# A change to a kernel

A Trainium2 kernel in Tile for eight cores. Each change is traced through the code before it is run; then its result is given, and at the end why.

## The inputs

From the reference program:

~~~python
kernel_name = 'mk_decoder_postln_d1_seqx_r8_822bce'
~~~

The reference program's inputs, by name, type and shape, before any split over the cores:

~~~text
x: bfloat16 [4, 256, 256]
ctx_1024: bfloat16 [4, 256, 128]
L0_attn_wq: bfloat16 [256, 256]
L0_attn_wk: bfloat16 [256, 64]
L0_attn_wv: bfloat16 [256, 64]
L0_attn_wo: bfloat16 [256, 256]
L0_xattn_Wq: bfloat16 [128, 128]
L0_xattn_bq: bfloat16 [128]
L0_xattn_Wk: bfloat16 [128, 128]
L0_xattn_bk: bfloat16 [128]
L0_ffn_Wr: bfloat16 [8, 256]
L0_ffn_Wg: bfloat16 [8, 176, 256]
L0_ffn_Wu: bfloat16 [8, 176, 256]
L0_ffn_Wd: bfloat16 [8, 256, 176]
L0_ffn_Wsg: bfloat16 [352, 256]
L0_ffn_Wsu: bfloat16 [352, 256]
L0_ffn_Wsd: bfloat16 [256, 352]
~~~

## The kernel

This version passes the check below.

~~~python
import numpy as np
import concourse.bass as bass
from concourse import mybir
F32 = mybir.dt.float32
BF = mybir.dt.bfloat16
FH = mybir.dt.float16
ALU = mybir.AluOpType
ACTF = mybir.ActivationFunctionType
AX = mybir.AxisListType
ALL = ("core_a", "core_b", "hbm")
PAIR = ("core_a", "core_b")
def input_shard_spec():
    return {
        "x": (PAIR, None, None),
        "ctx_1024": (PAIR, None, None),
        "L0_ffn_Wg": (ALL, None, None),
        "L0_ffn_Wu": (ALL, None, None),
        "L0_ffn_Wd": (ALL, None, None),
        "L0_ffn_Wsg": (ALL, None),
        "L0_ffn_Wsu": (ALL, None),
        "L0_ffn_Wsd": (None, ALL),
    }
def _constants():
    ident = np.eye(128, dtype=np.float32)
    bf_bits = (ident.view(np.uint32) >> 16).astype(np.uint16)
    fh_bits = ident.astype(np.float16).view(np.uint16)
    rmask = np.zeros((128, 4), np.float32)
    p = np.arange(128)
    rmask[p, (p // 8) % 4] = 1.0
    rm_bits = (rmask.view(np.uint32) >> 16).astype(np.uint16)
    masks = _masks().transpose(1, 0, 2).reshape(128, 256)
    return np.concatenate([bf_bits, rm_bits, masks, fh_bits], axis=1)
def _masks():
    out = np.zeros((2, 128, 2, 64), np.float32)
    key, i = np.arange(128)[:, None], np.arange(64)[None, :]
    for h in range(2):
        out[h, :, 0] = key <= 64 * h + i
        out[h, :, 1] = 128 + key <= 64 * (3 - h) + i
    return (out.view(np.uint32) >> 16).astype(np.uint16).reshape(2, 128, 128)
def kernel(tc, ins, outs):
    nc = tc.nc
    with (
        tc.sbuf_pool(name="sb", bufs=1) as sb,
        tc.psum_pool(name="ps", bufs=1) as ps,
        tc.manual_schedule(),
    ):
        _body(tc, nc, sb, ps, ins, outs[0])
def _body(tc, nc, sb, ps, ins, out):
    pid = nc.vector.partition_id()
    half = pid % 2
    cst_d = nc.inline_tensor(_constants(), name="cst")
    def big():
        return ps.tile([128, 2, 512], F32, name="big", bufs=2)
    def pa(shape, dt=F32):
        return ps.tile(shape, dt, name="pa", bufs=2)
    def rot(shape, dt=F32):
        return ps.tile(shape, dt, name="rot", bufs=2)
    cst = sb.tile([128, 516], mybir.dt.uint16, name="cst")
    idb = cst[:, 0:128].bitcast(BF)
    rmask = cst[:, 128:132].bitcast(BF)
    mtab = cst[:, 132:388].bitcast(BF).rearrange("p (h n) -> p h n", h=2)
    idh = cst[:, 388:516].bitcast(FH)
    xn = sb.tile([128, 2, 256], BF, name="xn")
    wk = sb.tile([128, 2, 64], BF, name="wk")
    wq = sb.tile([128, 2, 256], BF, name="wq")
    wv = sb.tile([128, 2, 64], BF, name="wv")
    gun = sb.tile([110, 2, 2, 256], BF, name="gun")
    dn = sb.tile([128, 2, 2, 110], BF, name="dn")
    ctx = sb.tile([128, 2, 128], BF, name="ctx")
    xw = sb.tile([128, 2, 128], BF, name="xw")
    xb = sb.tile([128, 2], BF, name="xb")
    wo = sb.tile([128, 2, 256], BF, name="wo")
    wr = sb.tile([8, 256], BF, name="wr")
    nc.sync.dma_start(out=cst[:, 0:132], in_=cst_d[:, 0:132])
    nc.scalar.dma_start(out=xn[:], in_=ins["x"][0].rearrange("(t p) d -> p t d", p=128))
    nc.sync.dma_start(out=wk[:], in_=ins["L0_attn_wk"][:, :].rearrange("(c p) n -> p c n", p=128))
    nc.scalar.dma_start(out=wq[:], in_=ins["L0_attn_wq"][:, :].rearrange("(c p) n -> p c n", p=128))
    nc.sync.dma_start(out=ctx[:], in_=ins["ctx_1024"][0].rearrange("(t p) c -> p t c", p=128))
    nc.scalar.preload_act_table(ACTF.Exp)
    nc.sync.dma_start(out=xw[:, 0], in_=ins["L0_xattn_Wq"][:, :])
    nc.sync.dma_start(out=xw[:, 1], in_=ins["L0_xattn_Wk"][:, :])
    nc.sync.dma_start(out=cst[:, 132:516], in_=cst_d[:, 132:516])
    for u, (we, ws) in enumerate((("L0_ffn_Wg", "L0_ffn_Wsg"), ("L0_ffn_Wu", "L0_ffn_Wsu"))):
        nc.sync.dma_start(out=gun[0:88, u], in_=ins[we][0].rearrange("(j p) d -> p j d", p=88))
        nc.gpsimd.dma_start(out=gun[88:110, u], in_=ins[ws][:, :].rearrange("(j p) d -> p j d", p=22))
    nc.gpsimd.dma_start(out=xb[:, 0:1], in_=ins["L0_xattn_bq"][:].unsqueeze(1))
    nc.gpsimd.dma_start(out=xb[:, 1:2], in_=ins["L0_xattn_bk"][:].unsqueeze(1))
    nc.sync.dma_start(out=wv[:], in_=ins["L0_attn_wv"][:, :].rearrange("(c p) n -> p c n", p=128))
    for c in range(2):
        nc.sync.dma_start(out=dn[:, c, :, 0:88], in_=ins["L0_ffn_Wd"][0, c * 128:(c + 1) * 128, :].rearrange("p (j f) -> p j f", j=2))
        nc.gpsimd.dma_start(out=dn[:, c, :, 88:110], in_=ins["L0_ffn_Wsd"][c * 128:(c + 1) * 128, :].rearrange("p (j f) -> p j f", j=2))
    for s in range(2):
        nc.sync.dma_start(out=wo[64 * s:64 * s + 64], in_=ins["L0_attn_wo"][128 * s:128 * s + 128, :].rearrange("(c p) n -> p c n", p=64))
    nc.gpsimd.dma_start(out=wr[:], in_=ins["L0_ffn_Wr"][:, :])
    vaug = sb.tile([128, 2, 8, 9], BF, name="vaug")
    p0 = sb.tile([128, 8, 4, 128], BF, name="p0")
    p1 = sb.tile([128, 8, 4, 128], BF, name="p1")
    jk = sb.tile([128, 512], BF, name="jk")
    nc.vector.memset(jk[:], 0.0)
    mhalf = sb.tile([128, 1], F32, name="mhalf")
    nc.vector.memset(mhalf[:], -0.5)
    nc.vector.memset(vaug[:], 1.0)
    nc.vector.memset(p1[:, :, :, 0:64], 0.0)
    def warm(dst, n):
        for _ in range(n):
            nc.tensor.matmul(dst, lhsT=jk[:, 0:128], rhs=jk[:], start=True, stop=True)
    xT = sb.tile([128, 2, 256], BF, name="xT")
    xTq = sb.tile([128, 2, 128], BF, name="xTq")
    warm(big()[:, 0], 4)
    xt_ps = [pa([128, 256], BF) for _ in range(2)]
    for c in range(2):
        for t in range(2):
            nc.tensor.transpose(xt_ps[c][:, t * 128:(t + 1) * 128], xn[:, t, c * 128:(c + 1) * 128], idb)
    wkd = sb.tile([128, 2, 8, 4, 8], BF, name="wkd")
    rmf = sb.tile([128, 4, 128], BF, name="rmf")
    msk = sb.tile([128, 2, 64], BF, name="msk")
    nc.vector.tensor_copy(rmf[:], rmask.unsqueeze(2).to_broadcast([128, 4, 128]))
    for c in range(2):
        nc.vector.tensor_copy(wkd[:, c], wk[:, c].rearrange("p (g d) -> p g d", d=8).unsqueeze(2).to_broadcast([128, 8, 4, 8]))
    nc.scalar.copy(xT[:, 0], xt_ps[0][:])
    nc.vector.tensor_copy(xT[:, 1], xt_ps[1][:])
    nc.vector.tensor_copy(xTq[:, :, 0:64], xT[:, :, bass.ds(half * 64, 64)])
    nc.vector.tensor_copy(xTq[:, :, 64:128], xT[:, :, bass.ds(192 - half * 64, 64)])
    kT = sb.tile([128, 2, 256], BF, name="kT")
    qT = sb.tile([128, 2, 128], BF, name="qT")
    qx = sb.tile([128, 2, 4, 128], BF, name="qx")
    k_ps = [rot([128, 256]) for _ in range(2)]
    q_ps = [big() for _ in range(2)]
    for t in range(2):
        for c in range(2):
            nc.tensor.matmul(k_ps[t][:], lhsT=wkd[:, c, 4 * t:4 * t + 4].rearrange("p g r d -> p (g r d)"), rhs=xT[:, c], start=c == 0, stop=c == 1)
        for c in range(2):
            nc.tensor.matmul(q_ps[t][:, 0, 0:128], lhsT=wq[:, c, t * 128:(t + 1) * 128], rhs=xTq[:, c], start=c == 0, stop=c == 1)
        nc.scalar.copy(kT[:, t], k_ps[t][:])
        nc.vector.tensor_copy(qT[:, t], q_ps[t][:, 0, 0:128])
        nc.vector.tensor_tensor(qx[:, t], qT[:, t:t + 1].to_broadcast([128, 4, 128]), rmf[:], ALU.mult)
    scale = 1.0 / np.sqrt(8.0)
    def s0(ga):
        s = big()
        for i in range(2):
            g = ga + i
            t, b = g // 4, 32 * (g % 4)
            nc.tensor.matmul(s[:, i], lhsT=kT[b:b + 32, t, 0:128], rhs=qx[b:b + 32, t].rearrange("p r q -> p (r q)"), start=True, stop=True)
        return s
    def e0(s, ga):
        nc.scalar.activation(p0[:, ga:ga + 2].rearrange("p g r q -> p (g r q)"), s[:].rearrange("p g n -> p (g n)"), ACTF.Exp, scale=scale)
    def m0(ga):
        dst = p0[:, ga:ga + 2, :, 0:64].rearrange("p g r q -> p (g r) q")
        nc.vector.tensor_tensor(dst, dst, msk[:, 0:1].to_broadcast([128, 8, 64]), ALU.mult)
    def s1(ga):
        s = big()
        for i in range(2):
            for t in range(2):
                b = 32 * ((ga + i) % 4)
                nc.tensor.matmul(s[:, i, t * 256:(t + 1) * 256], lhsT=kT[b:b + 32, t, 128:256], rhs=qx[b:b + 32, t, :, 64:128], start=True, stop=True)
        return s
    def e1(s, ga, i):
        dst = p1[:, ga + i:ga + i + 5:4, :, 64:128]
        nc.scalar.activation(dst, s[:, i].rearrange("p (t r q) -> p t r q", t=2, r=4), ACTF.Exp, scale=scale)
    def m1(ga, i, eng):
        for t in range(2):
            g = ga + i + 4 * t
            eng.tensor_tensor(p1[:, g, :, 64:128], p1[:, g, :, 64:128], msk[:, 1:2].to_broadcast([128, 4, 64]), ALU.mult)
    po = {}
    begun = set()
    def pv(g, kt):
        c = (g % 4) // 2
        src = p1 if kt else p0
        for r in range(4):
            slot = ((g // 4) * 2 + g % 2) * 4 + r
            nc.tensor.matmul(po[c][:, slot, :], lhsT=src[:, g, r, :], rhs=vaug[:, kt, g, :], start=c not in begun, stop=True, skip_group_check=True)
            begun.add(c)
    sA = s0(0)
    e0(sA, 0)
    ct_ps = rot([128, 4, 128], BF)
    for t in range(2):
        nc.tensor.transpose(ct_ps[:, t], ctx[:, t], idb)
    for t in range(2):
        nc.tensor.transpose(ct_ps[:, 2 + t], xw[:, t], idb)
    cT = sb.tile([128, 4, 128], BF, name="cT")
    nc.vector.tensor_copy(cT[:], ct_ps[:])
    sB = s0(4)
    e0(sB, 4)
    qk = sb.tile([128, 2, 256], F32, name="qk")
    qk_ps = [rot([128, 256]), pa([128, 256])]
    nc.vector.tensor_copy(msk[:].rearrange("p s q -> p (s q)"), mtab[:, bass.ds(half, 1)].rearrange("p o n -> p (o n)"))
    for i in range(2):
        nc.tensor.matmul(qk_ps[i][:], lhsT=cT[:, 2 + i], rhs=cT[:, 0:2].rearrange("p t n -> p (t n)"), start=True, stop=True)
        nc.vector.tensor_scalar(qk[:, i], qk_ps[i][:], xb[:, i:i + 1], None, ALU.add)
    wmg = sb.tile([128, 880], BF, name="wmg")
    wmd = sb.tile([110, 512], BF, name="wmd")
    wag = sb.tile([128, 8, 880], BF, name="wag")
    wad = sb.tile([110, 8, 512], BF, name="wad")
    gu_ps = pa([128, 2, 2, 2, 110], BF)
    for c in range(2):
        for u in range(2):
            for j in range(2):
                nc.tensor.transpose(gu_ps[:, c, u, j], gun[:, u, j, c * 128:(c + 1) * 128], idb[0:110, 0:110])
    nc.vector.tensor_copy(wmg[:], gu_ps[:].rearrange("p c u j f -> p (c u j f)"))
    sC = s1(0)
    e1(sC, 0, 0)
    e1(sC, 0, 1)
    en_ps = rot([128, 2, 256])
    for m in range(2):
        nc.tensor.matmul(en_ps[:, m], lhsT=qk[:, 0, m * 128:(m + 1) * 128], rhs=qk[:, 1], start=True, stop=True)
    sD = s0(2)
    e0(sD, 2)
    nmax = sb.tile([128, 2], F32, name="nmax")
    nc.vector.tensor_reduce(nmax[:], en_ps[:], AX.X, ALU.max, negate=True)
    ex = sb.tile([128, 2, 256], F32, name="ex")
    esum = sb.tile([128, 2], F32, name="esum")
    att = sb.tile([128, 2, 256], FH, name="att")
    for m in range(2):
        nc.scalar.activation(ex[:, m], en_ps[:, m], ACTF.Exp, bias=nmax[:, m:m + 1], accum_out=esum[:, m:m + 1])
    v_ps = rot([128, 2, 64])
    for t in range(2):
        for c in range(2):
            nc.tensor.matmul(v_ps[:, t], lhsT=xT[:, c, t * 128:(t + 1) * 128], rhs=wv[:, c], start=c == 0, stop=c == 1)
    nc.vector.tensor_copy(vaug[:, :, :, 0:8], v_ps[:].rearrange("p t (g d) -> p t g d", d=8))
    m0(0)
    m0(4)
    d_ps = pa([110, 2, 256], BF)
    for j in range(2):
        for c in range(2):
            nc.tensor.transpose(d_ps[:, j, c * 128:(c + 1) * 128], dn[:, c, j], idb)
    nc.vector.tensor_copy(wmd[:], d_ps[:].rearrange("p j d -> p (j d)"))
    with tc.collective(replica_groups=[list(range(8))], shared_outs=[wag[:], wad[:]], sems=2) as cc:
        inc = cc.remote_dma_broadcast_einops(wag[:], wmg[:], remote_sem=cc.sems[0], repeat="R p f -> S p R f")
        cc.wait_inc(cc.sems[0], inc, acquire=[wag[:]])
        cen = sb.tile([128, 2, 256], FH, name="cen")
        nc.gpsimd.memset(cen[:], -1.0 / 256)
        for t in range(2):
            nc.gpsimd.tensor_tensor(cen[:, t, t * 128:(t + 1) * 128], cen[:, t, t * 128:(t + 1) * 128], idh, ALU.add)
        inc = cc.remote_dma_broadcast_einops(wad[:], wmd[:], remote_sem=cc.sems[1], repeat="R p f -> S p R f")
        cc.wait_inc(cc.sems[1], inc, acquire=[wad[:]])
    wg_all = wag[:].rearrange("p r (c u j f) -> p r c u j f", c=2, u=2, j=2)
    wd_all = wad[:].rearrange("p r (j d) -> p r j d", j=2)
    m1(0, 0, nc.gpsimd)
    m1(0, 1, nc.gpsimd)
    sE = s0(6)
    e0(sE, 6)
    woT = sb.tile([128, 2, 256], BF, name="woT")
    wot_ps = rot([128, 2, 256], BF)
    for d in range(2):
        for c in range(2):
            nc.tensor.transpose(wot_ps[:, d, c * 128:(c + 1) * 128], wo[:, c, d * 128:(d + 1) * 128], idb)
    erec = sb.tile([128, 2], F32, name="erec")
    nc.vector.reciprocal(erec[:], esum[:])
    for m in range(2):
        nc.vector.tensor_scalar(att[:, m], ex[:, m], erec[:, m:m + 1], None, ALU.mult)
    nc.vector.tensor_copy(woT[:], wot_ps[:])
    po[0] = pa([128, 16, 9])
    po[1] = pa([128, 16, 9])
    for g in (0, 1, 4, 5):
        pv(g, 0)
    attc = sb.tile([128, 2, 256], FH, name="attc")
    at_ps = [rot([128, 256]) for _ in range(2)]
    for n in range(2):
        nc.tensor.matmul(at_ps[n][:], lhsT=idh, rhs=cen[:, n], start=True, stop=False)
        for m in range(2):
            nc.tensor.matmul(at_ps[n][:], lhsT=att[:, m, n * 128:(n + 1) * 128], rhs=cen[:, m], start=False, stop=m == 1)
    m0(2)
    sF = s1(2)
    e1(sF, 2, 0)
    e1(sF, 2, 1)
    nc.scalar.preload_act_table(ACTF.Silu)
    for n in range(2):
        nc.vector.tensor_copy(attc[:, n], at_ps[n][:])
    for g in (0, 4, 1, 5):
        pv(g, 1)
    m2_ps = rot([128, 2, 256])
    for c in range(2):
        for d in range(2):
            nc.tensor.matmul(m2_ps[:, c], lhsT=woT[:, d, c * 128:(c + 1) * 128], rhs=attc[:, d], start=d == 0, stop=d == 1)
    m0(6)
    y = sb.tile([128, 2, 16, 8], FH, name="y")
    rec = sb.tile([128, 2, 16], F32, name="rec")
    yT = sb.tile([128, 2, 128], FH, name="yT")
    m2 = sb.tile([128, 2, 256], FH, name="m2")
    def norm(c):
        nc.vector.reciprocal(rec[:, c], po[c][:, :, 8])
        nc.vector.tensor_tensor(y[:, c], po[c][:, :, 0:8], rec[:, c].unsqueeze(2).to_broadcast([128, 16, 8]), ALU.mult)
    def ytr(c):
        yt_ps = pa([128, 128], FH)
        nc.tensor.transpose(yt_ps[:], y[:, c].rearrange("p h d -> p (h d)"), idh)
        return yt_ps
    norm(0)
    nc.vector.tensor_copy(m2[:], m2_ps[:])
    m1(2, 0, nc.vector)
    m1(2, 1, nc.vector)
    for g in (2, 3, 6, 7):
        pv(g, 0)
    r2t_ps = rot([128, 2, 128])
    for m in range(2):
        for c in range(2):
            nc.tensor.matmul(r2t_ps[:, m], lhsT=attc[:, c, m * 128:(m + 1) * 128], rhs=xTq[:, c], start=m + c == 0, stop=False, skip_group_check=True)
    r12_ps = rot([128, 2, 256])
    for c in range(2):
        nc.tensor.matmul(r12_ps[:, 1], lhsT=xTq[:, c], rhs=attc[:, c], start=c == 0, stop=False, skip_group_check=True)
        nc.tensor.matmul(r12_ps[:, 0, c * 128:(c + 1) * 128], lhsT=xTq[:, c], rhs=idb, start=False, stop=False, skip_group_check=True)
    yt0 = ytr(0)
    nc.scalar.copy(yT[:, 0], yt0[:])
    for g in (2, 6, 3, 7):
        pv(g, 1)
    norm(1)
    def rmm(c):
        last = c == 1
        for m in range(2):
            nc.tensor.matmul(r2t_ps[:, m], lhsT=m2[:, c, m * 128:(m + 1) * 128], rhs=yT[:, c], start=False, stop=last, skip_group_check=True)
        nc.tensor.matmul(r12_ps[:, 0], lhsT=yT[:, c], rhs=wo[:, c], start=False, stop=last, skip_group_check=True)
        nc.tensor.matmul(r12_ps[:, 1], lhsT=yT[:, c], rhs=m2[:, c], start=False, stop=last, skip_group_check=True)
    rmm(0)
    yt1 = ytr(1)
    nc.vector.tensor_copy(yT[:, 1], yt1[:])
    rmm(1)
    wrT = sb.tile([128, 2, 8], BF, name="wrT")
    wrt_ps = pa([128, 2, 8], BF)
    for c in range(2):
        nc.tensor.transpose(wrt_ps[:, c], wr[:, c * 128:(c + 1) * 128], idb[0:8, 0:8])
    x2T = sb.tile([128, 2, 128], FH, name="x2T")
    nc.vector.tensor_copy(x2T[:].rearrange("p c q -> p (c q)"), r2t_ps[:].rearrange("p c q -> p (c q)"))
    nc.vector.tensor_copy(wrT[:], wrt_ps[:])
    sq = sb.tile([128, 256], BF, name="sq")
    var2 = sb.tile([128, 1], F32, name="var2")
    st = sb.tile([128, 6], F32, name="st")
    mv = sb.tile([128, 2], F32, name="mv")
    v2 = sb.tile([128, 1], F32, name="v2")
    e1v = sb.tile([128, 1], F32, name="e1v")
    rstd = sb.tile([128, 1], F32, name="rstd")
    nc.vector.bn_stats(st[:], r12_ps[:, 0])
    nc.scalar.activation(sq[:], r12_ps[:, 1], ACTF.Square, scale=1.0 / 16, accum_out=var2[:])
    nc.vector.bn_aggr(mv[:], st[:])
    nc.vector.tensor_scalar(e1v[:], mv[:, 1:2], 1e-5, 1e-5, ALU.add, ALU.mult)
    nc.gpsimd.tensor_tensor(v2[:], var2[:], e1v[:], ALU.add)
    nc.gpsimd.tensor_tensor(rstd[:], v2[:], mhalf[:], ALU.pow)
    sg = sb.tile([128, 10, 176], BF, name="sg")
    hh = sb.tile([128, 8, 2, 110], BF, name="hh")
    hrj = hh[:].rearrange("p r j f -> p (r j) f")
    x2 = sb.tile([128, 256], FH, name="x2")
    wts = sb.tile([128, 8], F32, name="wts")
    def gate(s, i, e):
        if e < 8:
            for c in range(2):
                nc.tensor.matmul(s[:, i, 0:352], lhsT=x2T[:, c], rhs=wg_all[:, e, c, :, :, 0:88], start=c == 0, stop=c == 1)
        else:
            for u in range(2):
                for c in range(2):
                    nc.tensor.matmul(s[:, i, 176 * u:176 * u + 176], lhsT=x2T[:, c], rhs=wg_all[:, 4 * (e - 8):4 * (e - 8) + 4, c, u, :, 88:110],
                                     start=c == 0, stop=c == 1)
    def act(s, n):
        nc.scalar.activation(sg[:, 2 * n:2 * n + 2], s[:, :, 0:176], ACTF.Silu, scale=rstd[:])
    def glu(s, n, pair):
        for i, e in enumerate(pair):
            if e < 8:
                nc.vector.scalar_tensor_tensor(hh[:, e, :, 0:88], sg[:, 2 * n + i].rearrange("p (j f) -> p j f", j=2), wts[:, e:e + 1],
                                               s[:, i, 176:352].rearrange("p (j f) -> p j f", j=2), ALU.mult, ALU.mult)
            else:
                nc.vector.scalar_tensor_tensor(hrj[:, 8 * (e - 8):8 * (e - 8) + 8, 88:110], sg[:, 2 * n + i].rearrange("p (j f) -> p j f", f=22), rstd[:],
                                               s[:, i, 176:352].rearrange("p (j f) -> p j f", f=22), ALU.mult, ALU.mult)
    hts = {}
    def tr(r0):
        ht_ps = rot([110, 4, 128], BF)
        for i in range(2):
            for j in range(2):
                nc.tensor.transpose(ht_ps[:, 2 * i + j], hh[:, r0 + i, j], idb)
        hts[r0] = ht_ps
    hT = sb.tile([110, 8, 2, 128], BF, name="hT")
    def cp(r0, eng):
        eng(hT[:, r0:r0 + 2].rearrange("p r j q -> p (r j) q"), hts[r0][:])
    def down(r0):
        for i in range(2):
            for j in range(2):
                nc.tensor.matmul(dn_ps[:], lhsT=hT[:, r0 + i, j], rhs=wd_all[:, r0 + i, j], start=False, stop=(r0 + i == 7 and j == 1))
    pairs = ((8, 9), (0, 1), (2, 3), (4, 5), (6, 7))
    ss = {}
    def gates(n):
        ss[n] = big()
        for i, e in enumerate(pairs[n]):
            gate(ss[n], i, e)
    gates(0)
    lg_ps = pa([128, 8])
    for c in range(2):
        nc.tensor.matmul(lg_ps[:], lhsT=x2T[:, c], rhs=wrT[:, c], start=c == 0, stop=c == 1)
    gates(1)
    top = sb.tile([128, 8], F32, name="top")
    nc.vector.max(top[:], lg_ps[:])
    dif = sb.tile([128, 8], F32, name="dif")
    nc.vector.tensor_scalar(dif[:], lg_ps[:], top[:, 0:1], 0.5, ALU.subtract, ALU.mult)
    sel = sb.tile([128, 8], F32, name="sel")
    nc.vector.tensor_scalar(sel[:], lg_ps[:], top[:, 1:2], None, ALU.is_ge)
    th = sb.tile([128, 8], F32, name="th")
    nc.scalar.activation(th[:], dif[:], ACTF.Tanh, scale=rstd[:])
    act(ss[0], 0)
    selr = sb.tile([128, 8], F32, name="selr")
    nc.vector.tensor_scalar(selr[:], sel[:], rstd[:], None, ALU.mult)
    den = sb.tile([128, 8], F32, name="den")
    nc.vector.tensor_scalar(den[:], th[:], -1.0, 1.0, ALU.mult, ALU.add)
    nc.vector.reciprocal(den[:], den[:])
    ee = sb.tile([128, 8], F32, name="ee")
    ssum = sb.tile([128, 1], F32, name="ssum")
    nc.vector.scalar_tensor_tensor(ee[:], th[:], 1.0, den[:], ALU.add, ALU.mult, accum_out=ssum[:])
    nc.vector.reciprocal(ssum[:], ssum[:])
    nc.vector.scalar_tensor_tensor(wts[:], ee[:], ssum[:], selr[:], ALU.mult, ALU.mult)
    glu(ss[0], 0, pairs[0])
    act(ss[1], 1)
    glu(ss[1], 1, pairs[1])
    nc.scalar.activation(x2[:], r12_ps[:, 1], ACTF.Copy, scale=rstd[:])
    dn_ps = pa([128, 256])
    for n in range(2, 5):
        gates(n)
        act(ss[n], n)
        if n == 2:
            nc.tensor.matmul(dn_ps[:], lhsT=idh, rhs=x2[:], start=True, stop=False)
        tr(2 * n - 4)
        glu(ss[n], n, pairs[n])
        cp(2 * n - 4, nc.scalar.copy)
        if n > 2:
            down(2 * n - 6)
    tr(6)
    down(4)
    cp(6, nc.vector.tensor_copy)
    down(6)
    st3 = sb.tile([128, 6], F32, name="st3")
    mv3 = sb.tile([128, 2], F32, name="mv3")
    nc.vector.bn_stats(st3[:], dn_ps[:])
    nc.vector.bn_aggr(mv3[:], st3[:])
    v3 = sb.tile([128, 1], F32, name="v3")
    rs3 = sb.tile([128, 1], F32, name="rs3")
    nc.gpsimd.tensor_scalar(v3[:], mv3[:, 1:2], 1e-5, None, ALU.add)
    nc.gpsimd.tensor_tensor(rs3[:], v3[:], mhalf[:], ALU.pow)
    res = sb.tile([128, 256], BF, name="res")
    nc.vector.tensor_scalar(res[:], dn_ps[:], mv3[:, 0:1], rs3[:], ALU.subtract, ALU.mult)
    every = sb.tile([128, 8, 256], BF, name="every")
    with tc.collective(replica_groups=[list(range(8))], shared_outs=[every[:]], sems=1) as cc:
        (recv,) = cc.sems
        inc = cc.remote_dma_broadcast_einops(every[:], res[:], remote_sem=recv, repeat="R p f -> S p R f")
        cc.wait_inc(recv, inc, acquire=[every[:]])
    ev = every[:].rearrange("p (b h) d -> p b h d", h=2)
    nc.scalar.dma_start(out=out[:, 64:192, :].rearrange("b p d -> p b d"), in_=ev[:, :, 1])
    ob = out[:, :, :].rearrange("b (k p) d -> p b k d", p=64)
    nc.sync.dma_start(out=ob[:, :, 0], in_=ev[0:64, :, 0])
    nc.sync.dma_start(out=ob[:, :, 3], in_=ev[64:128, :, 0])
~~~

## The check

Each version is built for the chip and then run in the instruction-level simulator with its race detector on. The run must end, and the outputs must be finite and agree with the reference within bounds. A version can fail by a data race, a semaphore race, a deadlock, NaN or inf, wrong values, a read of memory that it has not written, or a refusal by the build. The simulator fills memory that was never written with NaN and refuses most reads of bytes that still belong to an earlier tile. Tile gives a tile its slot at its first write; tiles of one tag take their slots in the order in which the code first writes them, while other ready work may be reordered; a deadlock over slots is found when the kernel is built.

## Change 1, to the kernel above

~~~diff
--- before.py
+++ after.py
@@ -1,6 +1,12 @@
 import numpy as np
 import concourse.bass as bass
 from concourse import mybir
+from concourse.libnrt import (
+    TRN2_NUM_CORES_PER_NODE,
+    PhysicalAddress,
+    get_dma_mask_from_physical,
+    logical_to_physical_core_id,
+)
 F32 = mybir.dt.float32
 BF = mybir.dt.bfloat16
 FH = mybir.dt.float16
@@ -9,6 +15,17 @@
 AX = mybir.AxisListType
 ALL = ("core_a", "core_b", "hbm")
 PAIR = ("core_a", "core_b")
+def _chip(logical, node):
+    first = logical - logical % 8
+    return [logical_to_physical_core_id(first + r, node, trn_type="TRN2") for r in range(8)], logical % 8
+def _gather_plan():
+    node = range(TRN2_NUM_CORES_PER_NODE)
+    alike = [logical_to_physical_core_id(k, 0, trn_type="TRN2") for k in node] == [logical_to_physical_core_id(k, 1, trn_type="TRN2") for k in node]
+    return TRN2_NUM_CORES_PER_NODE * (1 if alike else 4)
+def _route(arm):
+    cores, rank = _chip(arm.logical, arm.node_id_4)
+    masks = [get_dma_mask_from_physical(core, cores[0]) for core in cores]
+    return rank, PhysicalAddress.from_phys(cores[0]), masks[rank], sum(bin(m).count("1") for m in masks)
 def input_shard_spec():
     return {
         "x": (PAIR, None, None),
@@ -104,6 +121,8 @@
     def warm(dst, n):
         for _ in range(n):
             nc.tensor.matmul(dst, lhsT=jk[:, 0:128], rhs=jk[:], start=True, stop=True)
+    every = sb.tile([128, 8, 256], BF, name="every")
+    nc.gpsimd.memset(every[:], 0.0)
     xT = sb.tile([128, 2, 256], BF, name="xT")
     xTq = sb.tile([128, 2, 128], BF, name="xTq")
     warm(big()[:, 0], 4)
@@ -430,11 +449,14 @@
     nc.gpsimd.tensor_tensor(rs3[:], v3[:], mhalf[:], ALU.pow)
     res = sb.tile([128, 256], BF, name="res")
     nc.vector.tensor_scalar(res[:], dn_ps[:], mv3[:, 0:1], rs3[:], ALU.subtract, ALU.mult)
-    every = sb.tile([128, 8, 256], BF, name="every")
+    arms = _gather_plan()
     with tc.collective(replica_groups=[list(range(8))], shared_outs=[every[:]], sems=1) as cc:
         (recv,) = cc.sems
-        inc = cc.remote_dma_broadcast_einops(every[:], res[:], remote_sem=recv, repeat="R p f -> S p R f")
-        cc.wait_inc(recv, inc, acquire=[every[:]])
+        for arm in tc.SwitchCoreId([mybir.EngineType.Pool], n=arms):
+            rank, dst, mask, total = _route(arm)
+            cc.remote_dma(every[:, rank], res[:], remote_sem=recv, pid=dst.pnc, routing_id=dst.rid, dma_engine_mask=mask)
+            if rank == 0:
+                cc.wait_inc(recv, total, acquire=[every[:]])
     ev = every[:].rearrange("p (b h) d -> p b h d", h=2)
     nc.scalar.dma_start(out=out[:, 64:192, :].rearrange("b p d -> p b d"), in_=ev[:, :, 1])
     ob = out[:, :, :].rearrange("b (k p) d -> p b k d", p=64)
~~~

### Trace

1. The hunks in order.
 - The imports bring in four routing helpers.
 - `_chip`, `_gather_plan` and `_route` compute, at build time, a chip's eight physical cores, an arm count, a rank, a destination, an engine mask and a total of mask bits.
 - `every`, [128, 8, 256] BF, is allocated earlier and zeroed on GpSimd before `xT`.
 - The last collective replaces a broadcast to all eight cores with one `cc.remote_dma` per core, inside a switch on Pool. The `cc.wait_inc` stands under `if rank == 0`.
 - No PSUM tag, matmul shape or earlier semaphore is touched. The output DMAs are unchanged.

2. Space. `every` takes 8 * 256 * 2 = 4096 bytes per partition before and after, in a pool with `bufs=1` under its own name. The tag was already there, so the total does not grow if each tag owns its slot. This closes.

3. The new memset: `nc.gpsimd.memset(every[:], 0.0)`. The target is SBUF and the engine is GpSimd, which the Trainium skill lists as able to do a memset. It covers all eight rank slots. Other work on Pool includes the earlier weight DMAs and the later `memset(cen[:], ...)`, which writes another tile. On the same core no access to `every` precedes it. The operand is legal.

4. Can the memset on rank 0 erase data that a peer has already sent? The memset comes near the start. The send needs `res`, which depends on `dn_ps`, hence on `wag` and `wad`, which need a send from every core, rank 0 included. That chain alone does not put rank 0's memset before its own earlier send. The line that bears on it is `shared_outs=[every[:]]`: the destination is declared to the collective, whose ready signals peers wait for. The memset is a traced local write of that destination, so it precedes the declaration in program order. In addition, on rank 0 Pool issues the memset before its instructions for the first collective, which is weaker than completion. With the declared destination this closes.

5. Rank and slot by hand. For logical 0, `first = 0`, `rank = 0`, and the target is `every[:, 0]`. For logical 3, `first = 0`, `rank = 3`, and the target is `every[:, 3]` on `cores[0]`. For logical 7 the target is `every[:, 7]`. For logical 13, `first = 8`, `rank = 5`, and the destination is the core of logical 8. Each slot is [128, 256] BF, the shape of `res`. The eight slots are disjoint, so two senders never write the same bytes. The old `"R p f -> S p R f"` also put rank R in slot R.

6. Who needs which arm? `_gather_plan` returns the per-node count when nodes 0 and 1 map alike, else four times it. `_route` reads `arm.logical` and `arm.node_id_4`. Each runtime core takes one arm, so it sends once. The wait appears in several arms, those with logical 0, 8, 16 and so on, but one core runs at most one. How the builder numbers a wait repeated over arms is not printed.

7. The semaphore count. The mask of sender r is `get_dma_mask_from_physical(core, cores[0])`, used in its own send as `masks[rank]`. The total is the sum of set bits over all eight masks. If a send raises `recv` once per masked engine, the final value equals `total` exactly when all eight sends have landed, rank 0's own included. The Trainium skill says an ordinary DMA makes its semaphore climb by 16 or a larger multiple of 16. Whether a remote send with a mask counts set bits instead is not printed, so the match of `total` cannot be proved or refuted. Since the wait asks for the full sum, no subset of the sends meets it under that count.

8. Can some core hang? On ranks 1 to 7 no `wait_inc` is traced in the taken arm, and no peer sends to their `recv`. They wait for nothing that never comes. On rank 0 all eight senders take a send arm. No cycle is visible.

9. Is the read on rank 0 ordered after the landed data? The wait carries `acquire=[every[:]]` on Pool inside the switch. The output DMAs run on the SP and ACT queues and read `ev`, a view of `every`; the acquire makes it a write for dependency tracking, so those DMAs wait for Pool to leave the switch. This closes on rank 0.

10. What do ranks 1 to 7 write to `out`? Take rank 3. Its `every` receives the memset, then nothing: its arm writes `every[:, 3]` on `cores[0]`, not locally. It then runs `nc.scalar.dma_start(out=out[:, 64:192, :]...)` and both `nc.sync.dma_start(out=ob...)` lines, which are outside any condition. Every row of its `out` is filled from zeros. The read is of written bytes, finite, and races with nothing. Rank 7 is the same.

11. Does that matter? `out` is the whole [8, 256, 256] result on each core, and before the change every core filled it with the gathered rows. After it, one core of eight holds the result and seven hold zeros. A post-norm result is far from zero, so any comparison covering a second core fails. The check states that the outputs must agree with the reference; which core's copy is taken is not printed. The memset shows that the zero copies are intended, which would be harmless only if rank 0's copy alone were compared. No printed line says so.

12. Correction to a possible reading of step 10: the copies cannot repair each other unless `out` is one shared DRAM buffer. If it were, eight cores would write the same rows with differing data, also unfavourable to the change.

13. Weighing. The gather into rank 0 holds together: disjoint slots, a declared destination, a full-sum wait and an acquire. The count in step 7 and the repeated wait in step 6 rest on unseen builder lines. The one consequence that is certain on every schedule is zeros in the output of ranks 1 to 7. Under the printed check the forecast is finite but wrong values, with a substantial chance of a pass if only rank 0's output is compared.

Verdict before the run: it gives wrong values (chance of passing: 46 in 100).

### Result

The version passed the check.

## Why change 1 passed

A near version read memory that it had not written, or went out of bounds:

~~~text
concourse.bass_interp.WorkerFailure: Worker process crashed during simulation: 2 (exit code 1), 3 (exit code 1), 4 (exit code 1), 5 (exit code 1), 6 (exit code 1), 7 (exit code 1), 8 (exit code 1)
Worker 2 raised RuntimeError: Attempt to read data for sbuf tensor every_566 (id: 76) accessed memory that's uninitialized
(The other workers' errors are in this exception's `raised`, and on stderr.)
~~~

From that version to this one:

~~~diff
--- before.py
+++ after.py
@@ -122,4 +122,6 @@
         for _ in range(n):
             nc.tensor.matmul(dst, lhsT=jk[:, 0:128], rhs=jk[:], start=True, stop=True)
+    every = sb.tile([128, 8, 256], BF, name="every")
+    nc.gpsimd.memset(every[:], 0.0)
     xT = sb.tile([128, 2, 256], BF, name="xT")
     xTq = sb.tile([128, 2, 128], BF, name="xTq")
@@ -448,5 +450,4 @@
     res = sb.tile([128, 256], BF, name="res")
     nc.vector.tensor_scalar(res[:], dn_ps[:], mv3[:, 0:1], rs3[:], ALU.subtract, ALU.mult)
-    every = sb.tile([128, 8, 256], BF, name="every")
     arms = _gather_plan()
     with tc.collective(replica_groups=[list(range(8))], shared_outs=[every[:]], sems=1) as cc:
~~~

Ranks 1 to 7 send `res` into `every[:, rank]` on `cores[0]` and receive nothing, yet every core runs the three output DMAs over all of `every`. The near version allocated `every` just before the switch, with no local write. Its message names workers 2 to 8, not worker 1, and prints for worker 2 uninitialized SBUF of `every_566`; worker 1 is likely rank 0, and the failing read likely an output DMA. The two differing places are a move and an added write: `every` is now allocated early and `nc.gpsimd.memset(every[:], 0.0)` writes all eight slots, so those reads find zeros. The deciding rule, written before read, comes from the message.

On rank 0 the data replaces the zeros. The eight slots are disjoint, and `shared_outs=[every[:]]` ties peers' sends to the traced memset. `cc.wait_inc(recv, total, acquire=[every[:]])` holds rank 0's output reads for the full count. Elsewhere the arms announce nothing, and the join pads them to the largest total, so a read after the switch neither hangs nor starts early.

The pass also shows that zeros on the other seven cores are not rejected. Which core's `out` is compared is not printed; likely only rank 0's counts.

On a chip. No chip run of this version is shown, and a pass in the simulator leaves that open.

The trace in hindsight. Step 13 went wrong by calling "zeros in the output of ranks 1 to 7" the deciding consequence. The zeros are real, as step 10 traced, but that they fail the comparison was assumed: step 11 itself wrote that which core's copy is taken "is not printed". The deliberate `if rank == 0:` gather, with every send aimed at `cores[0]`, pointed to a result owned by one core, and the memset only makes the other cores' reads legal. An unseen comparison was thus treated as covering all cores.

Step 9 is also false in its reason. `cc.wait_inc` does not run on Pool by default; it declares a count, and the later reads of `every` wait for that count themselves, not for Pool to leave the switch. Steps 6 and 8 left open how arms with and without the wait meet: the join pads them. Step 7's doubt about `total` ends with the run, which finished and agreed; how each send counts is still not printed. Step 11 also misstates the shape of `out`: `ev` splits the 8 slots as `(b h)` with `h=2`, so `b` is 4 and the DMAs fill [4, 256, 256], not [8, 256, 256]; nothing in the forecast turned on it. Steps 2, 5 and 10 hold.

To carry over. When a broadcast to all cores becomes a gather to one, check that the other cores have written every byte they still read, and do not count their unused results as wrong values unless the comparison is known to cover them.
